# A change to a kernel

A Trainium2 kernel in raw Bass. Each change is traced through the code before it is run; then its result is given, and at the end why.

## The inputs

From the reference program:

~~~python
kernel_name = 'mk_decoder_postln_d2_seqx_r8_1349e8'
~~~

The reference program's inputs, by name, type and shape:

~~~text
x: float32 [4, 256, 256]
ctx_1024: float32 [4, 256, 128]
mask_BxS2_bf1: bool [4, 256]
L0_attn_weight_qkv: float32 [768, 256]
L0_attn_weight_out: float32 [256, 256]
L0_xattn_in_proj_w: float32 [256, 128]
L0_xattn_conv_w: float32 [256, 4]
L0_xattn_conv_b: float32 [256]
L0_xattn_x_proj_w: float32 [40, 256]
L0_xattn_dt_proj_w: float32 [256, 8]
L0_xattn_dt_proj_b: float32 [256]
L0_xattn_A_log: float32 [256, 16]
L0_xattn_D: float32 [256]
L0_ffn_Wr: float32 [256, 8]
L0_ffn_br: float32 [8]
L0_ffn_Wd: float32 [8, 256, 16]
L0_ffn_bd: float32 [8, 16]
L0_ffn_Wu: float32 [8, 16, 256]
L0_ffn_bu: float32 [8, 256]
L1_attn_Wq: float32 [256, 256]
L1_attn_Wk: float32 [256, 256]
L1_attn_Wv: float32 [256, 256]
L1_attn_Wo: float32 [256, 256]
L1_xattn_Wq: float32 [256, 2048]
L1_xattn_Wk: float32 [128, 1024]
L1_xattn_Wv: float32 [128, 1024]
L1_xattn_Wo: float32 [2048, 256]
L1_ffn_Wg: float32 [256, 8]
L1_ffn_W1: float32 [8, 256, 352]
L1_ffn_W3: float32 [8, 256, 352]
L1_ffn_W2: float32 [8, 352, 256]
L1_ffn_sw1: float32 [256, 352]
L1_ffn_sw3: float32 [256, 352]
L1_ffn_sw2: float32 [352, 256]
~~~

## The kernel

This version passes the check below. Parts that the changes do not touch are left out, as marked.

~~~python
from contextlib import ExitStack
import numpy as np
import concourse.bass as bass
from concourse import mybir
F32 = mybir.dt.float32
BF16 = mybir.dt.bfloat16
U32 = mybir.dt.uint32
U8 = mybir.dt.uint8
ALU = mybir.AluOpType
ACT = mybir.ActivationFunctionType
AX = mybir.AxisListType
P = 128
B, S, D = 4, 256, 256
# ... lines 14 to 18 left out
DI, DS, DC, DR = 256, 16, 4, 8
E, R = 8, 16
XH, XKV, XD = 16, 8, 128
# ... lines 22 to 27 left out
XSCALE = 1.0 / float(np.float32(np.sqrt(XD)))
# ... lines 29 to 34 left out
    def inc(self, step=1):
        self.n += step
        _LAST[:] = [(self.sem, self.n)]
        return self.sem, step
    def nth(self, i, step=1):
        return self.sem, (i + 1) * step
# ... lines 41 to 43 left out
    def inc(self):
        _LAST[:] = [(self.sem, self.value)]
        return self.sem, 1
class Banks:
    def __init__(self, ctx, nc, name, n):
        self.banks = [ctx.enter_context(nc.psum_tensor(f"{name}{i}", [P, 512], F32)) for i in range(n)]
        self.filled = Signal(ctx, nc, f"{name}_filled")
        self.drained = [Signal(ctx, nc, f"{name}{i}_drained") for i in range(n)]
        self.table, self.used = {}, 0
    def take(self, pe, *use):
        i, k = self.used % len(self.banks), self.used // len(self.banks)
        assert use not in self.table
        self.table[use] = (i, k, self.used)
        self.used += 1
        if k:
            pe.wait_ge(self.drained[i].sem, k)
        return self.banks[i]
    def get(self, eng, *use):
        i, _, n = self.table[use]
        eng.wait_ge(*self.filled.nth(n))
        return self.banks[i]
    def full(self, *use):
        return self.filled.nth(self.table[use][2])
    def drain(self, *use):
        i, k, _ = self.table[use]
        return Drained(self.drained[i].sem, k + 1)
    def empty(self, *use):
        i, k, _ = self.table[use]
        return self.drained[i].sem, k + 1
class Engine:
    def __init__(self, eng):
        self.eng, self.passed = eng, {}
    def wait_ge(self, sem, value):
# ... lines 77 to 83 stand in the diff
    for tick in range(1, ticks + 1):
        for i, (stage, steps) in enumerate(under_way):
            while done[i] * ticks < tick * steps:
                next(stage)
                done[i] += 1
    for stage, _ in under_way:
        assert next(stage, None) is None
def run_layers(ssm_front, attn0, ssm, moe0, attn1, xattn):
    def front(b):
        yield from moe0(b)
        yield from attn1(b)
# ... lines 95 to 101 stand in the diff
            (2, xattn, X_STEPS), (1, front, MOE0_STEPS + A_STEPS), (0, ssm, SSM_STEPS)) if 0 <= slot - lag < B]
        if slot == 1:
            under_way.append((last_attn0(), ATTN0_STEPS * (B - 2)))
        in_turns(*under_way)
def decoder(nc, a, out):
    ctx = ExitStack()
    with ctx:
        def sb(name, shape, dt=F32):
            return ctx.enter_context(nc.sbuf_tensor(name, shape, dt))
# ... lines 111 to 127 left out
        a_neg = sb("a_neg", [P, 2, DS])
# ... lines 129 to 136 left out
        ssm_p = sb("ssm_p", [P, 2, 4 + 1 + 1 + 1 + DS])
# ... lines 138 to 153 left out
        def arena(name, words):
# ... lines 155 to 158 left out
            def view(shape, dt=F32):
# ... lines 160 to 163 left out
                assert at[0] <= words, (name, at[0])
# ... lines 165 to 175 left out
        x_pt = one([2, 2 * DS + DR])
        dt_pt = one([DI])[2 * DS:2 * DS + DR, :]
# ... lines 178 to 181 left out
        bcd = one([T])[0:2 * DS + DR, :]
# ... lines 183 to 204 left out
        wx_q = two([KD, XH * XD])
        wx_k = two([XKV * XD])
        wx_v = two([XKV * XD])
        wx_o = two([XH, D])
        before_xattn = two([7840])
        two_again()
        two([(2 * KD * XH // 2 + 2 * XKV + 2 * XH) * XD])
        kx_feat = two([XKV, S])
        vx_tok = two([2, XKV * XD])
        NX = 3
        qx_feat = two([2, S])
        px = two([NX, 2, S])
        px_t = two([2, 2, S])
        ox_feat = two([2, S])
# ... lines 219 to 223 left out
        mask_raw = px_t.rearrange("p a b s -> p (a b s)")[:, 0:T // 4].bitcast(U8)
# ... lines 225 to 252 left out
        bc_dram = nc.dram_tensor("bc_dram", (2, DS, B, S), F32).ap()
# ... lines 254 to 256 left out
        x_psum = Banks(ctx, nc, "x_psum", 3)
        o_psum = Banks(ctx, nc, "o_psum", 1)
        names = """ld_attn0 ld_ssm ld_const ld_moe0 ld_x ld_rope ld_attn1 ld_xattn ld_w13 ld_w2 ld_shared ld_moe1
# ... lines 260 to 264 left out
            ox_used route_exp oh_ready slots_ready""".split()
        sg = {n: signal(n) for n in names}
# ... lines 267 to 271 left out
        def added(k):
            return sg["y_added"].nth(k // DS * (DS - 1) + max(k % DS - 1, 0))
# ... lines 274 to 282 left out
        def _(eng):
            pe = Engine(eng)
            mm, tr = nc.tensor.matmul, nc.tensor.transpose
            def turn(name, b, tiles, psum=psum):
                ps = psum.take(pe, name, b)
# ... lines 288 to 290 left out
                ins.then_inc(*psum.filled.inc())
            def project(name, b, feat, w):
                ps = psum.take(pe, name, b)
                for h in range(2):
                    for k in range(KD):
                        ins = mm(ps[:, h * D:(h + 1) * D], feat(h, k), w[:, k, :], start=(k == 0), stop=(k == KD - 1))
                ins.then_inc(*psum.filled.inc())
            def ssm_front(hf):
                cols = slice(hf * 512, (hf + 1) * 512)
                pe.wait_ge(*loaded("ld_ssm"))
                for et in range(2):
                    ps = psum.take(pe, "xin", hf, et)
                    mm(ps[:, :], in_pt[:, et * P:(et + 1) * P], ctx_t[:, cols],
                       start=True, stop=True).then_inc(*psum.filled.inc())
                yield
                yield
                pe.wait_ge(*sg["u_ready"].nth(2 * hf + 1))
                uf = u[:, :, :, :].rearrange("p e b s -> p e (b s)")
                ps = psum.take(pe, "bc", hf)
                for et in range(2):
                    ins = mm(ps[0:2 * DS + DR, :], x_pt[:, et, :], uf[:, et, cols], start=(et == 0), stop=(et == 1))
                ins.then_inc(*psum.filled.inc())
                yield
                pe.wait_ge(*psum.empty("bc", hf))
                for et in range(2):
                    ps = psum.take(pe, "dp", hf, et)
                    mm(ps[:, :], dt_pt[:, et * P:(et + 1) * P], bcd[2 * DS:2 * DS + DR, cols],
                       start=True, stop=True).then_inc(*psum.filled.inc())
                yield
                yield
                yield
            def qkv0(t):
                for name, c0, c1 in (("qk0", 0, 512), ("v0", 512, 768)):
                    ps = psum.take(pe, name, t)
                    for k in range(KD):
                        ins = mm(ps[:, 0:c1 - c0], x0_feat[:, k, t * P:(t + 1) * P], w_qkv[:, k, c0:c1],
                                 start=(k == 0), stop=(k == KD - 1))
                    ins.then_inc(*psum.filled.inc())
            def attn0(b):
                pe.wait_ge(*loaded("ld_attn0"))
                for i in range(4):
                    for t in qkv0_steps[b][i]:
                        qkv0(t)
                    yield
                pe.wait_ge(*sg["o0_ready"].nth(b))
                pe.wait_ge(*loaded("ld_const"))
                turn("o0t", b, lambda h, k: qkv[:, 2 * b + h, k * P:(k + 1) * P])
                yield
                pe.wait_ge(*psum.empty("o0t", b))
                project("proj0", b, lambda h, k: xx_feat[:, k, h * P:(h + 1) * P], w_o0)
                yield
                yield
                yield
            def ssm(b):
                for _ in range(DS + 4):
                    yield
                pe.wait_ge(*sg["y_ready"].nth(b))
                ps = psum.take(pe, "yt", b)
                for lt in range(2):
                    for et in range(2):
                        ins = tr(ps[:, lt * DI + et * P:lt * DI + (et + 1) * P], y_sum[:, et, lt * P:(lt + 1) * P],
                                 ident[:, :])
                ins.then_inc(*psum.filled.inc())
                yield
                yield
                yield
            def moe0(b):
                pe.wait_ge(*sg["x2_ready"].nth(2 * b + 1))
                pe.wait_ge(*loaded("ld_moe0"))
                turn("x2t", b, lambda h, k: x_tok[:, 2 * b + h, k * P:(k + 1) * P])
                yield
                pe.wait_ge(*psum.empty("x2t", b))
                ps = psum.take(pe, "gate0", b)
                for h in range(2):
                    for k in range(KD):
                        ins = mm(ps[:, h * E:(h + 1) * E], x_feat[:, k, h * P:(h + 1) * P], w_r[:, k, :],
                                 start=(k == 0), stop=(k == KD - 1))
                ins.then_inc(*psum.filled.inc())
                ps = psum.take(pe, "hid0", b)
                for k in range(KD):
                    ins = mm(ps[:, 0:S], w_d[:, k, :], x_feat[:, k, :], start=(k == 0), stop=(k == KD - 1))
                ins.then_inc(*psum.filled.inc())
# ... lines 373 to 387 stand in the diff
                for h in range(2):
                    mm(ps[:, h * D:(h + 1) * D], h_w[:, h * P:(h + 1) * P], w_u[:, :], start=True, stop=False)
                    ins = mm(ps[:, h * D:(h + 1) * D], w_e_t[:, h * P:(h + 1) * P], b_u[:, :], start=False, stop=True)
                ins.then_inc(*psum.filled.inc())
                yield
                yield
            def attn1(b):
# ... lines 395 to 399 left out
                for h in range(2):
                    ps = psum.take(pe, "qk1", b, h)
                    for k in range(KD):
                        ins = mm(ps[:, :], x_feat[:, k, h * P:(h + 1) * P], w_qk1[:, k, :],
                                 start=(k == 0), stop=(k == KD - 1))
                    ins.then_inc(*psum.filled.inc())
# ... lines 406 to 408 left out
                for name, c0 in (("q1t", 0), ("k1t", D)):
                    ps = psum.take(pe, name, b)
# ... lines 411 to 414 left out
                    ins.then_inc(*psum.filled.inc())
# ... lines 416 to 422 left out
                for g in range(4 + 2):
                    if 1 <= g < 5:
                        c = g - 1
                        pe.wait_ge(*psum.empty("s1a", b, c))
                        ps = psum.take(pe, "pta", b, c)
                        for j in range(4):
                            ins = tr(ps[:, j * P:(j + 1) * P], p_qk[:, c % 2, j, :], ident[:, :])
                        ins.then_inc(*psum.filled.inc())
                    if g < 4:
                        pe.wait_ge(*sg["khead_ready"].nth(b * HEADS + 4 * g + 3))
                        ps = psum.take(pe, "s1a", b, g)
                        mm(ps[:, :], q_feat[:, g // 2, 0:P], k_head[:, g % 2, :, 0:P], start=True, stop=False)
                        mm(ps[:, :], ident_bf[:, :], causal.broadcast_to([P, 4, P]),
                           start=False, stop=True).then_inc(*psum.filled.inc())
                    yield
                    if 1 <= g < 5:
                        c = g - 1
                        for i in range(2):
                            pe.wait_ge(*psum.empty("s1b", b, 2 * c + 1))
                            ps = psum.take(pe, "ptb", b, c, i)
                            for j in range(4):
                                ins = tr(ps[:, j * P:(j + 1) * P], p_qk[:, c % 2, 4 + 2 * j + i, :], ident[:, :])
                            ins.then_inc(*psum.filled.inc())
                    if g < 4:
                        for i in range(2):
                            ps = psum.take(pe, "s1b", b, 2 * g + i)
                            mm(ps[:, :], q_feat[:, g // 2, P:S], k_head[:, g % 2, 2 * i:2 * i + 2, :], start=True, stop=False)
                            mm(ps[:, :].rearrange("p (h k) -> p h k", h=2)[:, :, P:S], ident_bf[:, :],
                               causal.broadcast_to([P, 2, P]), start=False, stop=True).then_inc(*psum.filled.inc())
                    if g >= 2:
# ... lines 453 to 456 left out
                        ps = psum.take(pe, "ov1", b, c)
                        for j in range(4):
                            h = 4 * c + j
                            o = ps[32 * j:32 * j + 32, 0:S]
                            mm(o, v_aug[:, 0, h, :], p_t0[:, c % 2, j, :], start=True, stop=False)
                            ins = mm(o[:, P:S], v_aug[:, 1, h, :], p_t1[:, c % 2, j, :], start=False, stop=True)
                        ins.then_inc(*psum.filled.inc())
                    yield
                for h in range(2):
                    for c in range(4):
                        pe.wait_ge(*psum.empty("ov1", b, c))
                    ps = psum.take(pe, "on1", b, h)
                    for g in range(4):
                        ins = tr(ps[:, g * P:(g + 1) * P], o_heads[:, g, h * P:(h + 1) * P], ident[:, :])
                    ins.then_inc(*psum.filled.inc())
# ... lines 472 to 480 left out
            def xattn(b):
                pe.wait_ge(*loaded("ld_xattn"))
                for g in range(0, XKV, 2):
                    ps = x_psum.take(pe, "kx", b, g)
                    for i in range(2):
                        ins = mm(ps[:, i * S:(i + 1) * S], wx_k[:, (g + i) * XD:(g + i + 1) * XD],
                                 ctx_t[:, b * S:(b + 1) * S], start=True, stop=True)
                    ins.then_inc(*x_psum.filled.inc())
                for kt in range(2):
                    for i in range(2):
                        ps = x_psum.take(pe, "vx", b, kt, i)
                        mm(ps[:, :], ctx_t[:, b * S + kt * P:b * S + (kt + 1) * P],
                                     wx_v[:, i * 512:(i + 1) * 512], start=True, stop=True).then_inc(*x_psum.filled.inc())
                pe.wait_ge(*sg["x4_ready"].nth(2 * b + 1))
                turn("x4t", b, lambda h, k: x_tok[:, 2 * b + h, k * P:(k + 1) * P], x_psum)
                pe.wait_ge(*x_psum.empty("x4t", b))
# ... lines 497 to 503 stand in the diff
                        ps = x_psum.take(pe, "pxt", b, h)
                        for kt in range(2):
                            for qt in range(2):
                                ins = tr(ps[:, kt * S + qt * P:kt * S + (qt + 1) * P],
                                         px[:, h % NX, qt, kt * P:(kt + 1) * P], ident[:, :])
                        ins.then_inc(*x_psum.filled.inc())
                    if i < XH:
                        ps = x_psum.take(pe, "qx", b, i)
                        for k in range(KD):
# ... lines 513 to 541 stand in the diff
            for t in range(0, NT, 2):
                pe.wait_ge(*sg["x5_ready"].nth(t + 1))
                turn("x5t", t, lambda h, k: x_tok[:, t + h, k * P:(k + 1) * P])
            for t in range(0, NT, 2):
                pe.wait_ge(*psum.empty("x5t", t))
            pe.wait_ge(*loaded("ld_shared"))
            ps = psum.take(pe, "route")
            for t in range(NT):
                for k in range(KD):
                    ins = mm(ps[:, t * E:(t + 1) * E], x5_feat[:, k, t * P:(t + 1) * P], w_g[:, k, :],
                             start=(k == 0), stop=(k == KD - 1))
            ins.then_inc(*psum.filled.inc())
            def shared_hidden(hf, chunks):
                for c in chunks:
                    c0, m = HC[c]
                    for name, w in (("sh1", ws_1), ("sh3", ws_3)):
                        ps = psum.take(pe, name, hf, c)
                        for k in range(KD):
                            ins = mm(ps[0:m, :], w[:, k, c0:c0 + m], x5_feat[:, k, hf * 512:(hf + 1) * 512],
                                     start=(k == 0), stop=(k == KD - 1))
                        ins.then_inc(*psum.filled.inc())
            def shared_out(hf):
                for c in range(3):
                    pe.wait_ge(*psum.empty("sh3", hf, c))
                for t in range(0, 4, 2):
                    ps = psum.take(pe, "sh2", hf, t)
                    for i in range(2):
                        for c, (c0, m) in enumerate(HC):
                            ins = mm(ps[:, i * D:(i + 1) * D], hs[0:m, c, (t + i) * P:(t + i + 1) * P], ws_2[0:m, c, :],
                                     start=(c == 0), stop=(c == 2))
                    ins.then_inc(*psum.filled.inc())
# ... lines 573 to 575 left out
            ps = psum.take(pe, "pos")
            for t in range(NT):
                for j in range(t):
                    mm(ps[:, t * E:(t + 1) * E], ones, oh_bf[:, j, :], start=(j == 0), stop=False)
                ins = mm(ps[:, t * E:(t + 1) * E], tri, oh_bf[:, t, :], start=(t == 0), stop=True)
            ins.then_inc(*psum.filled.inc())
# ... lines 582 to 590 left out
            for e in range(E + 1):
                if e < E:
                    pe.wait_ge(*psum.empty("xdt", e // 2 * 2))
                    for name, w in (("e1", w_1), ("e3", w_3)):
                        ps = psum.take(pe, name, e)
                        for c, (c0, m) in enumerate(HC):
                            for k in range(KD):
                                ins = mm(ps[0:m, c * P:(c + 1) * P], w[:, e, k, c0:c0 + m],
                                         xd_feat[:, k, e * P:(e + 1) * P], start=(k == 0), stop=(k == KD - 1))
                        ins.then_inc(*psum.filled.inc())
                if e:
                    pe.wait_ge(*psum.empty("e3", e - 1))
                    ps = psum.take(pe, "e2", e - 1)
                    for c, (c0, m) in enumerate(HC):
                        ins = mm(ps[:, 0:D], e_hid[0:m, (e - 1) % 2, c * P:(c + 1) * P], w_2[0:m, e - 1, c, :],
                                 start=(c == 0), stop=(c == 2))
                    ins.then_inc(*psum.filled.inc())
        @block.vector
        def _(eng):
# ... lines 610 to 615 left out
            def norm_stats(b, get, k=0):
                get(k)
# ... lines 618 to 634 left out
            def add_branch(b, name, *use):
                def get(k):
                    ps = psum.get(v, name, *use)
                    V.tensor_tensor(ln_r[:, k, :, :].rearrange("p a b -> p (a b)"), ps[:, :],
                                    T2(x_tok, b).rearrange("p a b -> p (a b)"),
                                    ALU.add).then_inc(*psum.drain(name, *use).inc())
                return get
# ... lines 642 to 645 left out
            def ssm_front(hf):
                yield
                cols = slice(hf * 512, (hf + 1) * 512)
                v.wait_ge(*psum.empty("xin", hf, 0))
                v.wait_ge(*psum.empty("xin", hf, 1))
                v.wait_ge(*sg["pads_clear"].nth(0))
                if hf:
                    v.wait_ge(*sg["u_ready"].nth(2 * hf - 1))
                for j in range(DC):
                    for et in range(2):
                        o = tmp_a[:, et, :].rearrange("p (b s) -> p b s", b=2)
                        src = x_pad[:, et, :, j:j + S]
                        if j == 0:
                            V.tensor_scalar(o, src, ssm_p[:, et, 0:1], ssm_p[:, et, 4:5], ALU.mult, ALU.add).then_inc(*sg["dve_step"].inc())
                        else:
                            V.scalar_tensor_tensor(o, src, ssm_p[:, et, j:j + 1], o, ALU.mult, ALU.add).then_inc(*(sg["conv_ready"] if j == DC - 1 else sg["dve_step"]).inc())
                    v.wait_ge(*last())
                yield
                ps = psum.get(v, "bc", hf)
                lk(V.tensor_copy(bcd[:, cols], ps[0:2 * DS + DR, :]), psum.drain("bc", hf))
                yield
                xb = ssm_flat["delta"][:, :, cols]
                for et in range(2):
                    ps = psum.get(v, "dp", hf, et)
                    V.tensor_scalar(xb[:, et, :], ps[:, :], ssm_p[:, et, 5:6], None, ALU.add).then_inc(*psum.drain("dp", hf, et).inc())
                v.wait_ge(*last())
                lk(V.scalar_tensor_tensor(tmp_a[:, :, :], xb, -1.0, xb, ALU.mult, ALU.min), sg["expo_arg"])
                yield
                v.wait_ge(*sg["softplus_t"].nth(hf))
                lk(V.tensor_scalar(tmp_a[:, :, :], tmp_b[:, :, :], 1.0, None, ALU.add), sg["softplus_w"])
                yield
                v.wait_ge(*sg["softplus_ln"].nth(hf))
                lk(V.scalar_tensor_tensor(tmp_a[:, :, :], tmp_a[:, :, :], -1.0, tmp_b[:, :, :], ALU.add, ALU.subtract))
                lk(V.tensor_tensor(tmp_a[:, :, :], ssm_flat["du"][:, :, cols], tmp_a[:, :, :], ALU.subtract))
                lk(V.scalar_tensor_tensor(xb, xb, 0.0, tmp_a[:, :, :], ALU.max, ALU.add))
                lk(V.tensor_tensor(ssm_flat["du"][:, :, cols], xb, ssm_flat["u"][:, :, cols], ALU.mult), sg["delta_ready"])
                yield
            kv = qkv.rearrange("p (m n) c -> p n m c", n=2)
            def attn0(b):
                m = b + 1
                yield
                for t in range(2 * b, 2 * b + 2):
                    v.wait_ge(*psum.empty("qk0", t))
                    v.wait_ge(*psum.empty("v0", t))
                for n in range(2):
                    q = kv[:, n, b, 0:D].unsqueeze(1).broadcast_to([P, m, D])
                    lk(V.tensor_tensor(prod0[:, 0:m, :], q, kv[:, n, 0:m, D:2 * D], ALU.mult))
                    lk(V.tensor_reduce(s0[:, n, :, 0:m].rearrange("p h m -> p m h"),
                                       prod0[:, 0:m, :].rearrange("p m (h d) -> p m h d", h=HEADS), AX.X, ALU.add))
                sm = s0[:, :, :, 0:m]
                wide = s0_stat.unsqueeze(3).broadcast_to([P, 2, HEADS, m])
                lk(V.tensor_reduce(s0_stat, sm, AX.X, ALU.max))
                lk(V.tensor_tensor(sm, sm, wide, ALU.subtract), sg["s0_arg"])
                yield
                v.wait_ge(*sg["s0_exp"].nth(b))
                lk(V.tensor_reduce(s0_stat, sm, AX.X, ALU.add))
                lk(V.reciprocal(s0_stat, s0_stat))
                lk(V.tensor_tensor(sm, sm, wide, ALU.mult))
                yield
                for n in range(2):
                    o = prod0.rearrange("p a b -> p (a b)")[:, 0:D * m].rearrange("p (h d m) -> p h d m", h=HEADS, m=m)
                    pr = s0[:, n, :, 0:m].unsqueeze(2).broadcast_to([P, HEADS, DH, m])
                    vv = kv[:, n, 0:m, 2 * D:3 * D].rearrange("p m (h d) -> p h d m", h=HEADS)
                    lk(V.tensor_tensor(o, pr, vv, ALU.mult))
                    lk(V.tensor_reduce(kv[:, n, b, 0:D].rearrange("p (h d) -> p h d", h=HEADS), o, AX.X, ALU.add),
                       sg["o0_ready"] if n else None)
                yield
                yield
                yield
                v.wait_ge(*loaded("ld_x"))
                norm_stats(b, add_branch(b, "proj0", b), 1)
                yield
                norm_scale(b, sg["x1_ready"], 1)
                yield
            def ssm(b):
# ... lines 721 to 723 left out
                for i in range(DS + 2):
                    if 1 <= i <= DS:
                        k = b * DS + i - 1
# ... lines 727 to 735 left out
                    if i >= 2:
                        k = b * DS + i - 2
# ... lines 738 to 744 left out
                v.wait_ge(*sg["y_added"].nth((b + 1) * (DS - 1) - 1))
# ... lines 746 to 764 left out
            def moe0(b):
# ... lines 766 to 769 left out
                if b:
                    v.wait_ge(*psum.full("wt0", b - 1))
                yield
                ps = psum.get(v, "gate0", b)
# ... lines 774 to 781 left out
                lk(V.scalar_tensor_tensor(G[4], G[3], -4.0, G[1], ALU.mult, ALU.add))
                yield
                first_of_max(G[4], G[5], G[6], stat, eid_rev[:, :], 2)
                lk(V.tensor_tensor(G[7], G[3], G[6], ALU.add))
                lk(V.tensor_tensor(G[8], G[7], G[1], ALU.mult))
                lk(V.tensor_reduce(stat, G[8], AX.X, ALU.add))
# ... lines 788 to 799 stand in the diff
                norm_scale(b, sg["x3_ready"])
                yield
            def attn1(b):
                yield
                v.wait_ge(*loaded("ld_rope"))
                for h in range(2):
                    ps = psum.get(v, "qk1", b, h)[:, :].rearrange("p (g i c) -> p g i c", i=8, c=2)
# ... lines 807 to 809 left out
                    if b and not h:
                        v.wait_ge(*psum.full("k1t", b - 1))
# ... lines 812 to 819 left out
                def keys(g):
                    for j in range(4):
                        if g >= 2 or b:
                            v.wait_ge(*psum.full("s1b", b if g >= 2 else b - 1, 2 * ((g - 2) % 4) + 1))
# ... lines 824 to 830 left out
                for g in range(4):
                    if g >= 2 or b:
                        v.wait_ge(*psum.empty("s1b", b if g >= 2 else b - 1, 2 * ((g - 2) % 4) + 1))
                    ps = psum.get(v, "s1a", b, g)
# ... lines 835 to 837 left out
                    for i in range(2):
                        ps = psum.get(v, "s1b", b, 2 * g + i)
# ... lines 840 to 844 left out
                for _ in range(4):
                    yield
                for h in range(2):
                    ps = psum.get(v, "on1", b, h)[:, :].rearrange("p (h c) -> p h c", h=HEADS)
                    if b and not h:
                        v.wait_ge(*psum.full("o1t", b - 1))
# ... lines 851 to 857 left out
                yield
                norm_scale(b, sg["x4_ready"])
                yield
            def xattn(b):
                if not b:
                    v.wait_ge(*loaded("ld_mask"))
# ... lines 864 to 877 stand in the diff
                        v.wait_ge(*sg["sexp_ready"].nth(2 * (b * XH + h) + 1))
                        lk(V.reciprocal(x_inv[:, j, :], x_sum[:, j, :]))
                        for qt in range(2):
                            V.tensor_scalar(px[:, j, qt, :], px[:, j, qt, :], x_inv[:, j, qt:qt + 1],
                                            mask_any[:, b:b + 1], ALU.mult, ALU.mult).then_inc(*sg["pn_ready"].inc())
                    if 1 <= i < XH + 1:
                        h = i - 1
                        j = h % NX
                        ps = x_psum.get(v, "sx", b, h)
                        if h >= NX:
                            v.wait_ge(*x_psum.full("pxt", b, h - NX))
                        for qt in range(2):
                            V.tensor_tensor_reduce(px[:, j, qt, :], ps[:, qt * S:(qt + 1) * S], mask_add[:, b, :],
                                                   XSCALE, -3e38, ALU.add, ALU.max, x_max[:, j, qt:qt + 1]
                                                   ).then_inc(*(x_psum.drain("sx", b, h) if qt else sg["dve_step"]).inc())
# ... lines 893 to 898 stand in the diff
                    V.tensor_tensor(ln_r[:, k, :, :].rearrange("p a b -> p (a b)"), ps[:, :],
                                    T2(x_tok, b).rearrange("p a b -> p (a b)"),
                                    ALU.add).then_inc(*o_psum.drain("ox", b).inc())
                norm_stats(b, get, 1)
                norm_scale(b, sg["x5_ready"], 1)
                yield
            run_layers(ssm_front, attn0, ssm, moe0, attn1, xattn)
# ... lines 906 to 908 left out
            v.wait_ge(*o_psum.empty("ox", B - 1))
            ps = psum.get(v, "route")
# ... lines 911 to 921 left out
            ps = psum.get(v, "pos")
# ... lines 923 to 936 left out
            def shared(hf):
                for c, (_, m) in enumerate(HC):
                    v.wait_ge(*psum.empty("sh1", hf, c))
                    ps = psum.get(v, "sh3", hf, c)
                    lk(V.tensor_tensor(hs[0:m, c, :], hs[0:m, c, :], ps[0:m, :], ALU.mult), psum.drain("sh3", hf, c))
            def shared_add(hf):
                for t in range(0, 4, 2):
                    ps = psum.get(v, "sh2", hf, t)
# ... lines 945 to 951 left out
            for e in range(0, E, 2):
                ps = psum.get(v, "xdt", e)
                V.tensor_copy(xd_feat[:, :, e * P:(e + 2) * P], ps[:, :].rearrange("p (k t) -> p k t", k=KD)).then_inc(*psum.drain("xdt", e).inc())
            for e in range(E):
                ps = psum.get(v, "e3", e)
                v.wait_ge(*psum.empty("e1", e))
                if e >= 2:
                    v.wait_ge(*psum.full("e2", e - 2))
# ... lines 960 to 963 left out
            for b in range(B):
                def get(k):
                    for h in range(2):
                        t = 2 * b + h
                        V.scalar_tensor_tensor(ln_r[:, k, h, :], og[:, t, :], Q1[3][:, t:t + 1], x_tok[:, t, :],
                                                    ALU.mult, ALU.add).then_inc(*sg["dve_step"].inc())
                norm_stats(b, get)
                norm_scale(b, sg["final_ready"])
        @block.scalar
        def _(eng):
# ... lines 974 to 977 left out
            def drain(dst, name, *use, cut=512, ring=psum):
                ps = ring.get(act, name, *use)
                src = ps[:, 0:cut]
                if len(dst.shape) == 3:
                    src = src.rearrange("p (a b) -> p a b", a=dst.shape[1])
                elif len(dst.shape) == 4:
                    src = src.rearrange("p (a b c) -> p a b c", a=dst.shape[1], b=dst.shape[2])
                return copy(dst, src, ring.drain(name, *use))
# ... lines 986 to 988 left out
            def ssm_front(hf):
                cols = slice(hf * 512, (hf + 1) * 512)
                for et in range(2):
                    if hf:
                        act.wait_ge(*sg["conv_ready"].nth(1))
                    drain(x_pad[:, et, :, DC - 1:], "xin", hf, et)
                yield
                for et in range(2):
                    act.wait_ge(*sg["conv_ready"].nth(2 * hf + et))
                    A(u[:, et, 2 * hf:2 * hf + 2, :].rearrange("p b s -> p (b s)"), tmp_a[:, et, :],
                      ACT.Silu).then_inc(*sg["u_ready"].inc())
                yield
                yield
                if hf:
                    act.wait_ge(*psum.empty("bc", 1))
                    nc.scalar.dma_start(bc_rows(1), bcd[0:2 * DS, cols]).then_inc(*sg["bc_stored1"].inc(16))
                yield
                act.wait_ge(*sg["expo_arg"].nth(hf))
                A(tmp_b[:, :, :], tmp_a[:, :, :], ACT.Exp).then_inc(*sg["softplus_t"].inc())
                yield
                act.wait_ge(*sg["softplus_w"].nth(hf))
                A(du[:, :, :, :].rearrange("p e b s -> p e (b s)")[:, :, cols], tmp_a[:, :, :],
                  ACT.Ln).then_inc(*sg["softplus_ln"].inc())
                yield
            def attn0(b):
                for i in range(4):
                    for t in qkv0_steps[b][i]:
                        drain(qkv[:, t, 0:512], "qk0", t)
                        drain(qkv[:, t, 512:768], "v0", t, cut=256)
                    if i == 2:
                        act.wait_ge(*sg["s0_arg"].nth(b))
                        A(s0[:, :, :, 0:b + 1], s0[:, :, :, 0:b + 1], ACT.Exp,
                          scale=float(DH) ** -0.5).then_inc(*sg["s0_exp"].inc())
                    yield
                if b:
                    act.wait_ge(*psum.full("proj0", b - 1))
                drain(xx_feat[:, :, :], "o0t", b)
                for _ in range(4):
                    yield
            def ssm(b):
# ... lines 1029 to 1031 left out
                for n in range(DS + 2):
                    k = b * DS + n
                    if n < DS:
# ... lines 1035 to 1044 left out
                for _ in range(5):
                    yield
            def moe0(b):
                drain(x_feat[:, :, :], "x2t", b)
                yield
                act.wait_ge(*sg["gate_arg"].nth(b))
# ... lines 1051 to 1057 stand in the diff
                drain(x_feat[:, :, :], "x3t", b)
                yield
                ps = psum.get(act, "v1", b)
                act.wait_ge(*sg["ones_ready"].nth(0))
                if b:
                    act.wait_ge(*psum.full("ov1", b - 1, 3))
# ... lines 1064 to 1067 left out
                ps = psum.get(act, "q1t", b)
# ... lines 1069 to 1071 left out
                for _ in range(3):
                    yield
                for g in range(4 + 2):
                    if 1 <= g < 5:
                        c = g - 1
                        if c >= 2:
                            act.wait_ge(*psum.full("ov1", b, c - 2))
                        drain(p_t0[:, c % 2, :, 0:P], "pta", b, c)
                    if g < 4:
                        if g >= 2:
                            act.wait_ge(*psum.full("ptb", b, g - 2, 1))
                        act.wait_ge(*sg["max_ready"].nth(3 * (4 * b + g)))
                        ps = psum.get(act, "s1a", b, g)
# ... lines 1085 to 1091 left out
                    if g < 4:
                        for i in range(2):
                            act.wait_ge(*sg["max_ready"].nth(3 * (4 * b + g) + 1 + i))
                            ps = psum.get(act, "s1b", b, 2 * g + i)
# ... lines 1096 to 1100 left out
                    if g >= 2:
                        drain(o_heads[:, g - 2, :], "ov1", b, g - 2, cut=S)
# ... lines 1103 to 1107 left out
                yield
            def xattn(b):
                for g in range(0, XKV, 2):
                    drain(kx_feat[:, g:g + 2, :], "kx", b, g, ring=x_psum)
                for kt in range(2):
                    for i in range(2):
# ... lines 1114 to 1129 stand in the diff
                        act.wait_ge(*sg["smax_ready"].nth(b * XH + h))
                        for qt in range(2):
                            A(px[:, j, qt, :], px[:, j, qt, :], ACT.Exp, bias=x_nmax[:, j, qt:qt + 1],
                              accum_out=x_sum[:, j, qt:qt + 1]).then_inc(*sg["sexp_ready"].inc())
                    yield
                yield
            run_layers(ssm_front, attn0, ssm, moe0, attn1, xattn)
            act.wait_ge(*o_psum.empty("ox", B - 1))
# ... lines 1138 to 1141 left out
            def shared(hf):
                for c, (_, m) in enumerate(HC):
                    ps = psum.get(act, "sh1", hf, c)
                    if hf:
                        act.wait_ge(*psum.full("sh2", 0, 2))
# ... lines 1147 to 1149 left out
            def expert_out(e):
                drain(oe[:, e, :], "e2", e, cut=D)
            for e in range(E):
                ps = psum.get(act, "e1", e)
# ... lines 1154 to 1161 left out
        def _(eng):
# ... lines 1163 to 1175 left out
            def ssm_front(hf):
                for _ in range(FRONT_STEPS):
                    yield
            def attn0(b):
                for _ in range(ATTN0_STEPS - 2):
                    yield
                root(1)
                yield
                yield
            def ssm(b):
                pool.wait_ge(*sg["delta_ready"].nth(b // 2))
                for n in range(DS + 3):
                    k = b * DS + n
                    if n < DS:
# ... lines 1190 to 1195 left out
                    if n >= 4:
                        k -= 3
                        pool.wait_ge(*sg["seen_ready"].nth(k))
                        if b and n == 4:
                            pool.wait_ge(*psum.full("yt", b - 1))
                        if n > 4:
                            pool.wait_ge(*sg["y_added"].nth(b * (DS - 1) + n - 5))
# ... lines 1203 to 1210 left out
            def moe0(b):
                for _ in range(MOE0_STEPS - 2):
# ... lines 1213 to 1216 left out
            def attn1(b):
                if not b:
                    pool.wait_ge(*psum.full("v0", NT - 1))
                    pool.wait_ge(*sg["delta_ready"].nth(1))
                    pool.wait_ge(*sg["bc_stored1"].nth(0, 16))
                    G.memset(v_aug[:, :, :, DH:], 0.0).then_inc(*sg["pool_step"].inc())
                    pool.wait_ge(*last())
                    G.memset(v_aug[:, :, :, DH:DH + 1], 1.0).then_inc(*sg["ones_ready"].inc())
                for _ in range(A_STEPS - 2):
                    yield
                root()
# ... lines 1228 to 1234 stand in the diff
            run_layers(ssm_front, attn0, ssm, moe0, attn1, xattn)
            pool.wait_ge(*sg["slots_ready"].nth(0))
            pool.wait_ge(*sg["zeroed"].nth(0, 16))
            for t in range(NT):
                G.indirect_dma_start(
                    xd_dram, bass.IndirectOffsetOnAxis(ap=slot_u[:, 0, t:t + 1], axis=0), x_tok[:, t, :], None).then_inc(*sg["xd_scattered"].inc(16))
# ... lines 1241 to 1244 left out
            for _ in range(B):
                root()
        @block.sync
        def _(eng):
# ... lines 1249 to 1274 left out
            load(wx_o, a["wx_o"], "ld_xattn")
# ... lines 1276 to 1279 left out
            load(bc_rows(0), bcd[0:2 * DS, 0:512], "bc_stored0")
            def load_bc(b):
                for n in range(DS):
                    k = b * DS + n
# ... lines 1284 to 1289 left out
            sp.wait_ge(*psum.full("v0", NT - 1))
# ... lines 1291 to 1303 left out
            sp.wait_ge(*o_psum.empty("ox", B - 1))
# ... lines 1305 to 1323 left out
            assert all(sg[n].n == 16 * k for n, k in loads.items())
# ... lines 1325 to 1344 left out
def kernel(**inputs):
# ... lines 1346 to 1357 left out
    arrays = dict(
# ... lines 1359 to 1372 left out
        wx_q=tiles(w["L1_xattn_Wq"]), wx_k=w["L1_xattn_Wk"], wx_v=w["L1_xattn_Wv"], wx_o=tiles(w["L1_xattn_Wo"]),
# ... lines 1374 to 1388 left out
~~~

## The check

Each version is built for the chip and then run in the instruction-level simulator with its race detector on. The run must end, and the outputs must be finite and agree with the reference within bounds. A version can fail by a data race, a semaphore race, a deadlock, NaN or inf, wrong values, a read of memory that it has not written, or a refusal by the build. The simulator fills memory that was never written with NaN and refuses most reads of bytes that still belong to an earlier tile. The race detector takes semaphore waits and drains, with what follows from them, as order. Queue order serves between TensorE's matmuls and transposes, except in the row-tile case below; on another engine it does not order a compute instruction's write after an earlier compute instruction's read, whatever the distance. It also counts as data races, when nothing orders them, two engines on one PSUM bank and 32-partition quadrant, reads included; two matmuls from different row tiles of one tiling mode into one bank and quadrant; and two Pool instructions in which different Q7 cores both read or both write the same 16 partitions, the cores being counted from each operand's start partition. A wait on an engine's compute instruction covers its earlier compute instructions. Most reads of SBUF or PSUM bytes last written under another tensor's name are refused, padding included.

## Change 1, to the kernel above

~~~diff
--- before.py
+++ after.py
@@ -77,7 +77,7 @@
         if self.passed.get(id(sem), 0) < value:
             self.eng.wait_ge(sem, value)
             self.passed[id(sem)] = value
-FRONT_STEPS, ATTN0_STEPS, SSM_STEPS, MOE0_STEPS, A_STEPS, X_STEPS = 6, 8, DS + 7, 8, 21, XH + 6
+FRONT_STEPS, ATTN0_STEPS, SSM_STEPS, MOE0_STEPS, A_STEPS, X_STEPS = 6, 8, DS + 7, 11, 21, XH + 7
 def in_turns(*under_way):
     ticks = 4 * max(steps for _, steps in under_way)
     done = [0] * len(under_way)
@@ -95,7 +95,10 @@
     def last_attn0():
         for b in range(2, B):
             yield from attn0(b)
-    in_turns((ssm_front(0), FRONT_STEPS), (attn0(0), ATTN0_STEPS))
+    head = {"f": ssm_front(0), "a": attn0(0)}
+    for stage in "ffafafafafaaaa":
+        next(head[stage])
+    assert all(next(stage, None) is None for stage in head.values())
     in_turns((ssm_front(1), FRONT_STEPS), (attn0(1), ATTN0_STEPS), (ssm(0), SSM_STEPS))
     for slot in range(1, B + 2):
         under_way = [(stage(slot - lag), steps) for lag, stage, steps in (
@@ -373,15 +376,18 @@
                 yield
                 yield
                 yield
+                yield
                 pe.wait_ge(*sg["w_ready"].nth(b))
                 ps = psum.take(pe, "wt0", b)
                 for h in range(2):
                     ins = tr(ps[0:E, h * P:(h + 1) * P], g8[:, 9, h, :], ident[:, :])
                 ins.then_inc(*psum.filled.inc())
                 yield
+                yield
                 pe.wait_ge(*psum.empty("wt0", b))
                 ps = psum.take(pe, "spread0", b)
                 mm(ps[:, 0:S], spread[:, :], w_e_t[:, :], start=True, stop=True).then_inc(*psum.filled.inc())
+                yield
                 yield
                 pe.wait_ge(*psum.empty("spread0", b))
                 ps = psum.take(pe, "out0", b)
@@ -497,7 +503,30 @@
                 pe.wait_ge(*x_psum.empty("vx", b, 1, 1))
                 acc = o_psum.take(pe, "ox", b)
                 yield
-                for i in range(XH + 4):
+                for i in range(XH + 5):
+                    if i >= 5:
+                        h = i - 5
+                        pe.wait_ge(*x_psum.empty("pvx", b, h))
+                        for qt in range(2):
+                            ins = mm(acc[:, qt * D:(qt + 1) * D], ox_feat[:, h % 2, qt * P:(qt + 1) * P], wx_o[:, h, :],
+                                     start=(h == 0 and qt == 0), stop=(h == XH - 1), skip_group_check=True)
+                        ins.then_inc(*(o_psum.filled if h == XH - 1 else sg["ox_used"]).inc())
+                    if 4 <= i < XH + 4:
+                        h = i - 4
+                        pe.wait_ge(*x_psum.empty("pxt", b, h))
+                        ps = x_psum.take(pe, "pvx", b, h)
+                        for kt in range(2):
+                            ins = mm(ps[:, 0:S], vx_tok[:, kt, h // 2 * XD:(h // 2 + 1) * XD], px_t[:, h % 2, kt, :],
+                                     start=(kt == 0), stop=(kt == 1))
+                        ins.then_inc(*x_psum.filled.inc())
+                    if 1 <= i < XH + 1:
+                        h = i - 1
+                        pe.wait_ge(*x_psum.empty("qx", b, h))
+                        ps = x_psum.take(pe, "sx", b, h)
+                        for qt in range(2):
+                            ins = mm(ps[:, qt * S:(qt + 1) * S], qx_feat[:, h % 2, qt * P:(qt + 1) * P],
+                                     kx_feat[:, h // 2, :], start=True, stop=True)
+                        ins.then_inc(*x_psum.filled.inc())
                     if 3 <= i < XH + 3:
                         h = i - 3
                         pe.wait_ge(*sg["pn_ready"].nth(2 * (b * XH + h) + 1))
@@ -513,29 +542,6 @@
                             ins = mm(ps[:, 0:S], wx_q[:, k, i * XD:(i + 1) * XD], xx_feat[:, k, :],
                                      start=(k == 0), stop=(k == KD - 1))
                         ins.then_inc(*x_psum.filled.inc())
-                    if 1 <= i < XH + 1:
-                        h = i - 1
-                        pe.wait_ge(*x_psum.empty("qx", b, h))
-                        ps = x_psum.take(pe, "sx", b, h)
-                        for qt in range(2):
-                            ins = mm(ps[:, qt * S:(qt + 1) * S], qx_feat[:, h % 2, qt * P:(qt + 1) * P],
-                                     kx_feat[:, h // 2, :], start=True, stop=True)
-                        ins.then_inc(*x_psum.filled.inc())
-                    if 3 <= i < XH + 3:
-                        h = i - 3
-                        pe.wait_ge(*x_psum.empty("pxt", b, h))
-                        ps = x_psum.take(pe, "pvx", b, h)
-                        for kt in range(2):
-                            ins = mm(ps[:, 0:S], vx_tok[:, kt, h // 2 * XD:(h // 2 + 1) * XD], px_t[:, h % 2, kt, :],
-                                     start=(kt == 0), stop=(kt == 1))
-                        ins.then_inc(*x_psum.filled.inc())
-                    if i >= 4:
-                        h = i - 4
-                        pe.wait_ge(*x_psum.empty("pvx", b, h))
-                        for qt in range(2):
-                            ins = mm(acc[:, qt * D:(qt + 1) * D], ox_feat[:, h % 2, qt * P:(qt + 1) * P], wx_o[:, h, :],
-                                     start=(h == 0 and qt == 0), stop=(h == XH - 1), skip_group_check=True)
-                        ins.then_inc(*(o_psum.filled if h == XH - 1 else sg["ox_used"]).inc())
                     yield
                 yield
             run_layers(ssm_front, attn0, ssm, moe0, attn1, xattn)
@@ -788,12 +794,15 @@
                 lk(V.reciprocal(stat, stat))
                 lk(V.tensor_tensor(G[9], G[8], stat.unsqueeze(2).broadcast_to([P, 2, E]), ALU.mult), sg["w_ready"])
                 yield
+                yield
                 ps = psum.get(v, "wt0", b)
                 V.tensor_copy(w_e_t[:, :], ps[0:E, 0:S]).then_inc(*psum.drain("wt0", b).inc())
+                yield
                 yield
                 v.wait_ge(*psum.empty("hid0", b))
                 ps = psum.get(v, "spread0", b)
                 lk(V.tensor_tensor(h_w[:, :], h_relu[:, :], ps[:, 0:S], ALU.mult), psum.drain("spread0", b))
+                yield
                 yield
                 norm_stats(b, add_branch(b, "out0", b))
                 yield
@@ -864,14 +873,7 @@
                     lk(V.tensor_scalar(mask_add.rearrange("p b s -> p (b s)"), mask_raw, -NEG, NEG, ALU.mult, ALU.add))
                     lk(V.tensor_reduce(mask_any, mask_raw.rearrange("p (b s) -> p b s", b=B), AX.X, ALU.max))
                 yield
-                for i in range(XH + 4):
-                    if 3 <= i < XH + 3:
-                        h = i - 3
-                        ps = x_psum.get(v, "pxt", b, h)
-                        if h >= 2:
-                            v.wait_ge(*x_psum.full("pvx", b, h - 2))
-                        V.tensor_copy(px_t[:, h % 2, :, :].rearrange("p a b -> p (a b)"),
-                                      ps[:, :]).then_inc(*x_psum.drain("pxt", b, h).inc())
+                for i in range(XH + 5):
                     if 2 <= i < XH + 2:
                         h = i - 2
                         j = h % NX
@@ -893,6 +895,13 @@
                         v.wait_ge(*last())
                         V.tensor_scalar(x_nmax[:, j, :], x_max[:, j, :], -1.0, None,
                                         ALU.mult).then_inc(*sg["smax_ready"].inc())
+                    if 3 <= i < XH + 3:
+                        h = i - 3
+                        ps = x_psum.get(v, "pxt", b, h)
+                        if h >= 2:
+                            v.wait_ge(*x_psum.full("pvx", b, h - 2))
+                        V.tensor_copy(px_t[:, h % 2, :, :].rearrange("p a b -> p (a b)"),
+                                      ps[:, :]).then_inc(*x_psum.drain("pxt", b, h).inc())
                     yield
                 def get(k):
                     ps = o_psum.get(v, "ox", b)
@@ -1051,7 +1060,7 @@
                 A(g8[:, 1, :, :], g8[:, 0, :, :], ACT.Exp).then_inc(*sg["gate_exp"].inc())
                 ps = psum.get(act, "hid0", b)
                 A(h_relu[:, :], ps[:, 0:S], ACT.Relu, bias=b_d[:, 0:1]).then_inc(*psum.drain("hid0", b).inc())
-                for _ in range(7):
+                for _ in range(MOE0_STEPS - 1):
                     yield
             def attn1(b):
                 act.wait_ge(*psum.full("hid0", b))
@@ -1114,16 +1123,16 @@
                         drain(vx_tok[:, kt, i * 512:(i + 1) * 512], "vx", b, kt, i, ring=x_psum)
                 drain(xx_feat[:, :, :], "x4t", b, ring=x_psum)
                 yield
-                for i in range(XH + 4):
+                for i in range(XH + 5):
+                    if 4 <= i < XH + 4:
+                        h = i - 4
+                        if h >= 2:
+                            act.wait_ge(*sg["ox_used"].nth(b * (XH - 1) + h - 2))
+                        drain(ox_feat[:, h % 2, :], "pvx", b, h, cut=S, ring=x_psum)
                     if i < XH:
                         if i >= 2:
                             act.wait_ge(*x_psum.full("sx", b, i - 2))
                         drain(qx_feat[:, i % 2, :], "qx", b, i, cut=S, ring=x_psum)
-                    if 3 <= i < XH + 3:
-                        h = i - 3
-                        if h >= 2:
-                            act.wait_ge(*sg["ox_used"].nth(b * (XH - 1) + h - 2))
-                        drain(ox_feat[:, h % 2, :], "pvx", b, h, cut=S, ring=x_psum)
                     if 1 <= i < XH + 1:
                         h = i - 1
                         j = h % NX
@@ -1228,7 +1237,7 @@
                 yield
                 yield
             def xattn(b):
-                for _ in range(XH + 5):
+                for _ in range(X_STEPS - 1):
                     yield
                 root(1)
                 yield
~~~

### Trace

1. Hunks in order.
   - Constants: MOE0_STEPS 8→11, X_STEPS XH+6→XH+7 (22→23).
   - `run_layers`: the head pair is interleaved by the string `"ffafafafafaaaa"`.
   - PE `moe0`: three extra yields, around takes `wt0`, `spread0`, `out0` of ring `psum`.
   - PE `xattn`: XH+5 trips, order ox(i-5), pvx(i-4), sx(i-1), pxt(i-3), qx(i) on `x_psum` (3 banks) and `o_psum` (1 bank).
   - Vector `moe0`: three yields. Vector `xattn`: the px_t copy moves behind sx.
   - Scalar: `moe0` yields become MOE0_STEPS-1; in `xattn` pvx(i-4) moves in front of qx.
   - Pool `xattn`: X_STEPS-1 yields.

2. Yield counts. PE `moe0`: 1+4+2+2+2 = 11. Scalar: 1+10 = 11. Vector: 10 visible, where 7 were visible under the passing constant 8, so one is unseen and the total is 11. `xattn`: PE 1+21+1 = 23, Vector 1+21+1, Scalar 1+21+1, Pool 22+1. All agree with the constants.

3. Head string: six f, eight a, equal to the yields of `ssm_front` and `attn0`. Order f1 f2 a1 f3 a2 f4 a3 f5 a4 f6 a5..a8. PE f3 waits `u_ready` from Scalar f2, which waits `conv_ready` from Vector f2. PE f4 waits bc drained in Vector f3. Scalar f5 and f6 need Vector f4 and f5. Scalar a3 needs Vector a2, and PE a5 needs Vector a4. Every wait points at an earlier or equal step, so the head advances.

4. Can `xattn` block on its 3-bank ring? Steady takes are pvx(i-4), sx(i-1), pxt(i-3), qx(i). Take n waits for take n-3. pvx(i-4) waits sx(i-2), drained by Vector in trip i-1. sx(i-1) waits pxt(i-4), also Vector trip i-1. pxt(i-3) waits qx(i-1), Scalar trip i-1. qx(i) waits pvx(i-4), which Scalar drains first in trip i. No cycle. At i=5 ox takes h=0 after pvx 0 was drained at i=4; at i=20 only ox 15 remains.

5. Buffer reuse in `xattn`. px_t[h%2] is guarded by `x_psum.full("pvx", b, h - 2)`, filled one trip earlier. ox_feat is guarded by `ox_used` h-2, issued at i-1. qx_feat waits full sx(i-2), px waits full pxt(h-3). At h<2 of the next b, the fill being waited for follows all PE work of the former b, which covers its reads. `mask_raw` shares bytes with px_t, but its reads in b=0 come first and `lk` is followed by later waits. These close.

6. The new step totals also change `in_turns`, where all stages but `xattn` share ring `psum`. The core has 8 PSUM banks (the Trainium skill, PSUM page); `x_psum` has 3 and `o_psum` 1, so `psum` has at most 4. Which results are drained later than the step of their take? PE `attn0` takes `proj0` in step 6 (four qkv steps, o0t in 5). Vector reads it in `norm_stats(b, add_branch(b, "proj0", b), 1)` in step 7: one yield, then steps 2, 3, 4, then three yields. PE takes `yt` in `ssm` step 21 (20 yields first).

7. Slot 1 holds front(0), ssm(1) and `last_attn0` (16 steps), in that order per tick. Now max = 11+21 = 32, so ticks = 128. Front step n runs at tick 4(n-1)+1, attn0 step n at 8(n-1)+1, ssm step n at the first tick above 128(n-1)/23.

8. First `proj0` (b=2): step 6 at tick 41, drain in step 7 at tick 49. Front steps 12 and 13 come between: x3t, then qk1 h=0, qk1 h=1, and v1 if its take sits in lines 406-408. The fourth would be v1, which Vector does not need before its drain of proj0; its qk1 reads are takes two and three. It passes.

9. Second `proj0` (b=3): step 14, tick 105, after front step 27 of that tick. Its drain is Vector step 15 at tick 113, after front step 29 of that tick. Between them: front step 28 at tick 109, ssm step 21 at tick 112 (128·20/23 = 111.3), front step 29 at tick 113. Which attn1 steps are 28 and 29? They are attn1 steps 17 and 18.

10. Placement inside `attn1`. The g loop has 12 yields. Scalar has x3t in step 1, then v1, q1t, then `for _ in range(3)`. With one yield between v1 and q1t the loop starts at step 6 and ends at 17. After Scalar's loop only lines 1104-1108 remain, room for a drain and four yields (steps 18 to 21), which fits 21 in all. On Vector, the 8 loop steps plus `for _ in range(4)` reach the same step as PE's `on1`, namely 18, leaving o1t 19, the projection 20, `norm_scale` 21. Some of these lines are left out, but the total and the printed loops fit this placement.

11. Takes after proj0(3): ov1 c=3 (front 28; g=5 has no other take), yt(1) (tick 112), on1 h=0, on1 h=1 (front 29). The last is the fourth after proj0, so `take` waits for the drain of proj0(3). Vector at tick 113 runs front first: `for h in range(2): ps = psum.get(v, "on1", b, h)` waits for on1 h=1 to be filled. Its drain of proj0 comes only after that in its own queue. PE waits on Vector, Vector waits on PE: a cycle.

12. Does the earlier version avoid it? Max 29, ticks 116: proj0 at tick 95, front 25 (ov1) at 97, front 26 (on1 twice) at 101, then yt in the same tick after them. The fourth take was yt, which by its three trailing yields is read by Vector in step 22, after proj0's drain at tick 102. So it ran; three more moe0 steps put yt in front of on1.

13. Slots 2 and on have no attn0. yt(tick 112) to its drain (tick 117) sees on1 twice and o1t, three takes: fine. Races were not found in the new order.

14. Weighing: the cycle in slot 1 does not depend on timing, only on program order, and nothing earlier fails. The remaining doubt is the unseen attn1 yields. The forecast is a deadlock between PE `take("on1", 0, 1)` and Vector `get("on1", 0, 1)`.

Verdict before the run: it deadlocks (chance of passing: 14 in 100).

### Result

The version deadlocked.

~~~text
DeadlockException: Deadlock detected!
simulate(): machine quiescent with 39 timeline(s) still parked — deadlock:
  core 0 I-3144: parked on SemWait { wait: SyncWait { sync_type: semaphore, id: 100, ant_name: Some("psum_filled"), wait_mode: sem_ge_imm, wait_value: Some(78), wait_reg: None }, receive_overhead_ns: 7 }
  core 0 I-378: parked on SemWait { wait: SyncWait { sync_type: semaphore, id: 102, ant_name: Some("psum1_drained"), wait_mode: sem_ge_imm, wait_value: Some(19), wait_reg: None }, receive_overhead_ns: 29 }
[cut]
~~~

## Trying a fix

Step 11 found this. `psum_filled` 78 is take 77 from zero, `on1` h=1, the fill Vector wants; `psum1_drained` 19 is the drain of take 73, `proj0` of b=3, PE's wait. The printout is cut. `yt` must again follow both `on1` takes.

~~~diff
--- before.py
+++ after.py
@@ -346,5 +346,5 @@
                 yield
             def ssm(b):
-                for _ in range(DS + 4):
+                for _ in range(DS + 5):
                     yield
                 pe.wait_ge(*sg["y_ready"].nth(b))
@@ -355,5 +355,4 @@
                                  ident[:, :])
                 ins.then_inc(*psum.filled.inc())
-                yield
                 yield
                 yield
~~~

PE's `ssm` keeps 23 yields, but `yt` falls in step 22, tick 117, behind `on1` at 113 and likely `o1t`. Then `on1` h=1 is the third take after `proj0`, so Vector can finish `on1` and drain `proj0` before the fourth. The new risk is Vector's unprinted read of `yt`: were it before step 22, it could block. The old order, with `yt` as fourth take, speaks against that. A hidden race in `xattn` remains possible. Chance of passing: 82 in 100.

The patched version passed the check.

The run confirms that the cycle is gone, and it fits a read of `yt` in Vector step 22 or later; a chip run was not made. The patch cures the fault and keeps the whole change. It gives up one step between the take of `yt` and its read, which the forecast placed by guessing at left-out lines. "`yt` must again follow both `on1` takes" is too strong: draining `proj0` on Vector ahead of `on1` would also break the cycle (not run).

## Why change 1 failed

A take on a ring of four banks waits for the drain of the take four places earlier. A reader that waits for that take before it drains the earlier one blocks both queues. The rule comes from `Banks.take` and the in-order streams. Before the change `yt` was the fourth take, and Vector did not need it before draining `proj0`. The waits are real semaphore waits, so a chip would hang too (not run).

The trace in hindsight. The forecast was right. Step 11 decided it, resting on the tick counts of step 9. Step 10 inferred the `attn1` step numbers partly from left-out lines, and step 6 had only an upper limit of four `psum` banks; the message settles the four banks and agrees with the order of takes that step 10 led to, though it does not show the step numbers themselves. Step 12 placed the read of `yt` in Vector step 22 on left-out lines. The message does not show it, but the run of the patched version fits it: a read in step 21 would have blocked Vector ahead of `on1`. Steps 3 to 5 fit the patched version, which keeps that head order and `xattn` pipeline.

To carry over. When the step counts or the order of interleaved stages that share a ring of PSUM banks change, recompute the merged order of takes on TensorE against the merged order of drains on each reader. Look for a reader that waits, directly or through another engine, on a take lying a full ring or more behind a take which the same reader drains only later.
